# A hand-synchronised, five-engine software pipeline for graph attention with residual and layer norm over eight batches

A Trainium2 kernel in raw Bass, reviewed for correctness before it was run.

## The reference

~~~python
import numpy as np
import jax
import jax.numpy as jnp
def _softmax(x, axis=-1):
    return jax.nn.softmax(x, axis=axis)
def _gelu(x):
    return jax.nn.gelu(x, approximate=True)
def _silu(x):
    return jax.nn.silu(x)
def _sigmoid(x):
    return jax.nn.sigmoid(x)
def _layernorm(x, axis=-1, eps=1e-5):
    m = jnp.mean(x, axis=axis, keepdims=True)
    v = jnp.var(x, axis=axis, keepdims=True)
    return (x - m) / jnp.sqrt(v + eps)
def _scatter_add(tgt, idx, src, axis=0):
    return tgt.at[idx].add(src)
def _segment_sum(src, seg, n):
    return jax.ops.segment_sum(src, seg, n)
kernel_name = 'mk_adj_resnorm_d1_adj_512_8ec49c'
def setup_inputs(seed: int = 0):
    np.random.seed(seed)
    _w = jnp.asarray
    def _rec_inputs():
        import jax
        import jax.numpy as jnp
        _gk = jax.random.key(seed)
        x = -0.0002928 + 1 * jax.random.normal(jax.random.fold_in(_gk, 1), (8, 2048, 512), jnp.float32)
        _a = jax.random.bernoulli(jax.random.fold_in(_gk, 2), 0.00390625, (8, 2048, 2048))
        adj = _a.astype(jnp.int32)
        return x, adj
    x, adj = _rec_inputs()
    def _L0_gnn_setup():
        import jax, jax.numpy as jnp
        import numpy as np
        ALPHA = 0.2
        def _leaky(x):
            return jnp.where(x >= 0, x, ALPHA * x)
        key = jax.random.key(seed)
        k1, k2, k3, k4 = jax.random.split(key, 4)
        B, N, F_in, F_out = (4, 2048, 512, 512)
        h = jax.random.normal(k1, (B, N, F_in), dtype=jnp.float32)
        W = jax.random.normal(k2, (F_in, F_out), dtype=jnp.float32) * 0.05
        a = jax.random.normal(k3, (2 * F_out, 1), dtype=jnp.float32) * 0.05
        adj = jax.random.randint(k4, (B, N, N), 0, 2, dtype=jnp.int32)
        return {'h': h, 'W': W, 'a': a, 'adj': adj}
    _L0_gnn_all = _L0_gnn_setup()
    _L0_gnn_in = {k: v for k, v in _L0_gnn_all.items() if k in ('W', 'a', )}
    del _L0_gnn_all
    return {
        "x": x,
        "adj": adj,
        "L0_gnn_W": _L0_gnn_in["W"],
        "L0_gnn_a": _L0_gnn_in["a"],
    }
def reference(x, adj, L0_gnn_W, L0_gnn_a):
    import jax
    import jax.numpy as jnp
    def _L0_gnn_ref(h, W, a, adj):
        import jax, jax.numpy as jnp
        import numpy as np
        ALPHA = 0.2
        def _leaky(x):
            return jnp.where(x >= 0, x, ALPHA * x)
        F_out = W.shape[1]
        Wh = jnp.matmul(h, W)
        Wh_sg = jax.lax.stop_gradient(Wh)
        a1 = a[:F_out, 0]
        a2 = a[F_out:, 0]
        s_i = Wh_sg @ a1
        s_j = Wh_sg @ a2
        e = _leaky(s_i[:, :, None] + s_j[:, None, :])
        e = jnp.where(adj > 0, e, jnp.float32(-9000000000000000.0))
        attention = jax.nn.softmax(e, axis=1)
        h_prime = jnp.einsum('bij,bjf->bif', attention, Wh)
        return _leaky(h_prime)
    x = _layernorm(x + _L0_gnn_ref(x, L0_gnn_W, L0_gnn_a, adj), axis=-1)
    return x
_drawn_inputs = setup_inputs
def setup_inputs(seed=0):
    import zlib
    import numpy as np
    out = dict(_drawn_inputs(seed))
    spreads = {}
    factors = {}
    for name, (base, spread) in spreads.items():
        noise = np.random.default_rng([zlib.crc32(name.encode()), seed]).standard_normal(out[name].shape)
        drawn = base * np.exp(spread * noise) if base else spread * noise
        out[name] = jnp.asarray(drawn.astype(out[name].dtype))
    for name, factor in factors.items():
        out[name] = (out[name] * factor).astype(out[name].dtype)
    return out
~~~

## The kernel

A first version; none has passed the check yet.

The kernel computes a column-softmax graph attention layer, adds the input back and normalises each row, all in raw Bass with explicit semaphores. Partitions hold j and the free axis holds i, so the softmax runs along the free axis. The adjacency is turned into a bf16 additive mask and transposed on TensorE, and fp32 products are rebuilt from fp16 high and low halves. Each step works on tiles four to nine steps ahead, so loads, mask casts, scores, projections and output rows overlap, and the next batch's row sums and scales are prepared during the current batch.

~~~python
import concourse.bass as bass
from concourse import mybir
from contextlib import ExitStack
def graph_attention_resnorm(nc, x, adj, w, a, out):
    f32, f16, bf16, i32 = mybir.dt.float32, mybir.dt.float16, mybir.dt.bfloat16, mybir.dt.int32
    ALU, ACT, AX = mybir.AluOpType, mybir.ActivationFunctionType, mybir.AxisListType
    P = 128
    B, N, D = x.shape
    KT = D // P
    STEPS = N // P
    GT = 4
    GROUPS = STEPS // GT
    IT = STEPS // GT
    PAIR = 2
    CHUNKS = 4
    CR = STEPS // CHUNKS
    CS = CHUNKS // PAIR
    XS = 2
    RING = 4
    ALPHA = 0.2
    EPS = 1e-5
    RISE = 1 / ALPHA - 1
    MASKED = -float(2 ** 53)
    SHIFT = 10.0
    TOP = float(2 ** 14)
    TINY = 1e-30
    CAST, TURN, RECT, SCORE, SPLIT = 8, 6, 6, 5, 4
    x_rows = x.rearrange("b (t p) d -> b t p d", p=P)
    out_rows = out.rearrange("b (t p) d -> b p t d", p=P)
    adj_rows = adj.rearrange("b (t p) j -> b p t j", p=P)
    w_rows = w.rearrange("(t p) f -> p t f", p=P)
    a_rows = a.rearrange("(s f) o -> s (f o)", s=2)
    ctx = ExitStack()
    with ctx:
        def sb(name, shape, dt=f32):
            return ctx.enter_context(nc.sbuf_tensor(name, shape, dt))
        def pb(name, shape, dt=f32):
            return ctx.enter_context(nc.psum_tensor(name, shape, dt))
        def sem(name):
            return ctx.enter_context(nc.semaphore(name))
        adj_sb = sb("adj_sb", [P, RING, CR, PAIR * P], i32)
        mask = sb("mask", [P, 2, STEPS, PAIR * P], bf16)
        score = sb("score", [P, 2, N])
        prob_hi = sb("prob_hi", [P, 2 * GT, N], f16)
        prob_lo = sb("prob_lo", [P, 2 * GT, N], f16)
        val_hi = sb("val_hi", [P, 2 * GT, D], f16)
        val_lo = sb("val_lo", [P, 2 * GT, D], f16)
        acc = sb("acc", [P, STEPS, D])
        x_sb = sb("x_sb", [P, 2, D])
        xstat = sb("xstat", [P, 2, D])
        xres = sb("xres", [P, 2, D])
        hrect = sb("hrect", [P, 2, D])
        xt_hi = sb("xt_hi", [P, 2, KT * P], f16)
        xt_lo = sb("xt_lo", [P, 2, KT * P], f16)
        w_hi = sb("w_hi", [P, KT, D], f16)
        w_lo = sb("w_lo", [P, KT, D], f16)
        wa = sb("wa", [P, 2, D])
        si = sb("si", [P, N])
        si_next = sb("si_next", [P, N])
        diag = sb("diag", [P, GT, P])
        ident = sb("ident", [P, P])
        ident_b = sb("ident_b", [P, P], bf16)
        ones = sb("ones", [P, P])
        junk_d = sb("junk_d", [P, 2, D], bf16)
        junk_a = sb("junk_a", [P, 2, D], bf16)
        s1 = sb("s1", [P, STEPS])
        s2_next = sb("s2_next", [P, STEPS])
        s2 = sb("s2", [P, STEPS])
        l1 = sb("l1", [P, STEPS])
        small = sb("small", [P, 16])
        l1max, xmax, xinv, xscale_next, unscale_next = (small[:, c:c + 1] for c in range(5))
        xscale, unscale_cur, unscale_neg, unscale_pos = (small[:, c:c + 1] for c in range(5, 9))
        wmax, wtop, winv, wscale, wunit = (small[:, c:c + 1] for c in range(9, 14))
        peak = sb("peak", [P, 2])
        negm = sb("negm", [P, 2])
        colsum = sb("colsum", [P, 2])
        inv = sb("inv", [P, 2])
        wacol = sb("wacol", [P, 2 * KT])
        bn = sb("bn", [P, IT, 6])
        mv = sb("mv", [P, IT, 2])
        vareps = sb("vareps", [P, IT])
        rstd = sb("rstd", [P, IT])
        half = sb("half", [P, IT])
        w_sb = acc[:, 0:KT, :]
        w_scaled = acc[:, KT:2 * KT, :]
        a_sb = acc[:, 2 * KT:2 * KT + 2, :]
        turned = pb("turned", [P, N], bf16)
        proj = pb("proj", [P, D])
        aux = pb("aux", [P, D])
        main = [pb(f"main{k}", [P, D]) for k in range(IT)]
        start_in = sem("start_in")
        adj_in = [sem(f"adj_in{k}") for k in range(RING)]
        x_in = [sem(f"x_in{k}") for k in range(2)]
        xstat_in = [sem(f"xstat_in{k}") for k in range(2)]
        xres_in = [sem(f"xres_in{k}") for k in range(2)]
        stored = [sem(f"stored{k}") for k in range(GT)]
        const_made = sem("const_made")
        setup_vec = sem("setup_vec")
        wa_part = sem("wa_part")
        setup_act = sem("setup_act")
        setup_pe = sem("setup_pe")
        cast_done = sem("cast_done")
        turn_done = sem("turn_done")
        score_done = sem("score_done")
        rect_done = sem("rect_done")
        leaky_done = sem("leaky_done")
        negm_done = sem("negm_done")
        exp_done = sem("exp_done")
        phi_done = sem("phi_done")
        plo_done = sem("plo_done")
        inv_done = sem("inv_done")
        xt_done = sem("xt_done")
        xhi_done = sem("xhi_done")
        xlo_done = sem("xlo_done")
        proj_done = sem("proj_done")
        vhi_done = sem("vhi_done")
        vlo_done = sem("vlo_done")
        main_done = sem("main_done")
        freed_act = sem("freed_act")
        freed_vec = sem("freed_vec")
        hrect_done = sem("hrect_done")
        hscaled_done = sem("hscaled_done")
        hleaky_done = sem("hleaky_done")
        resid_done = sem("resid_done")
        bn_part = sem("bn_part")
        bn_done = sem("bn_done")
        rstd_part = sem("rstd_part")
        rstd_done = sem("rstd_done")
        norm_done = sem("norm_done")
        sums_vec = sem("sums_vec")
        sums_act = sem("sums_act")
        diag_done = sem("diag_done")
        spread_done = sem("spread_done")
        spread_read = sem("spread_read")
        scale_part = sem("scale_part")
        scale_done = sem("scale_done")
        switched = sem("switched")
        unscale_done = sem("unscale_done")
        passed = sem("passed")
        block = ctx.enter_context(nc.Block())
        def wait(eng, s, b, per_batch, count):
            v = b * per_batch + count
            if not isinstance(v, int) or v > 0:
                eng.wait_ge(s, v)
        def part(eng):
            eng.sem_inc(passed, 1)
        def real(b, l, ahead):
            return not isinstance(b, int) or 0 <= STEPS * b + l + ahead < STEPS * B
        def run(eng, step):
            for l in range(STEPS - CAST - 1, STEPS):
                step(-1, l)
            with eng.Fori(0, B - 1) as b:
                for l in range(STEPS):
                    step(b, l)
            for l in range(STEPS):
                step(B - 1, l)
        def place(b, l):
            return b + l // STEPS, l % STEPS
        @block.sync
        def _(sp):
            sp.dma_start(w_sb, w_rows).then_inc(start_in, 16)
            sp.dma_start(a_sb, a_rows.rearrange("s (o f) -> o s f", o=1).to_broadcast([P, 2, D])).then_inc(start_in, 16)
            def load_stat(b, t):
                wait(sp, sums_vec, b, 2 * STEPS, 2 * (t - 1))
                part(sp)
                wait(sp, sums_act, b, STEPS, t - 1)
                part(sp)
                sp.dma_start(xstat[:, t % 2, :], x_rows[b, t, :, :]).then_inc(xstat_in[t % 2], 16)
            def step(b, l):
                if b != B - 1 if isinstance(b, int) else True:
                    if not isinstance(b, int) and l < STEPS // XS or (isinstance(b, int) and b >= 0 and l < STEPS // XS):
                        for t in range(XS * l, XS * l + XS):
                            load_stat(b + 1, t)
                if real(b, l, CAST + 1):
                    pb_, pt = place(b, l + CAST + 1)
                    for c in range(CS):
                        k = CS * pt + c
                        r, ck = pt // PAIR, CS * (pt % PAIR) + c
                        wait(sp, cast_done, pb_, CS * STEPS, k - RING + 1)
                        part(sp)
                        sp.dma_start(
                            adj_sb[:, k % RING, :, :],
                            adj_rows[pb_, :, CR * ck:CR * ck + CR, r * PAIR * P:(r + 1) * PAIR * P],
                        ).then_inc(adj_in[k % RING], 16)
                if real(b, l, TURN):
                    pb_, pt = place(b, l + TURN)
                    wait(sp, xt_done, pb_, STEPS, pt - 1)
                    part(sp)
                    sp.dma_start(x_sb[:, pt % 2, :], x_rows[pb_, pt, :, :]).then_inc(x_in[pt % 2], 16)
                if isinstance(b, int) and b < 0:
                    return
                if l >= STEPS - GT:
                    t = l - (STEPS - GT)
                    for it in range(IT * t, IT * t + IT):
                        wait(sp, resid_done, b, STEPS, max(it - 1, 0))
                        part(sp)
                        sp.dma_start(xres[:, it % 2, :], x_rows[b, it, :, :]).then_inc(xres_in[it % 2], 16)
                    if t:
                        store(b, t - 1)
                    if t == GT - 1:
                        store(b, t)
            def store(b, t):
                wait(sp, norm_done, b, STEPS, IT * t + IT)
                part(sp)
                sp.dma_start(out_rows[b, :, IT * t:IT * t + IT, :], acc[:, IT * t:IT * t + IT, :]).then_inc(stored[t], 16)
            for t in range(STEPS):
                load_stat(0, t)
            run(sp, step)
            for t in range(GT):
                sp.wait_ge(stored[t], 16 * B)
        @block.gpsimd
        def _(pool):
            nc.gpsimd.memset(ident[:, :], 0.0).then_inc(const_made, 1)
            nc.gpsimd.memset(ones[:, :], 1.0).then_inc(const_made, 1)
            nc.gpsimd.memset(half[:, :], -0.5).then_inc(const_made, 1)
            pool.wait_ge(const_made, 3)
            nc.gpsimd.affine_select(out=ident[:, :], in_=ident[:, :], compare_op=ALU.not_equal, fill=1.0,
                                    base=0, pattern=[[-1, P]], channel_multiplier=1).then_inc(const_made, 1)
            pool.wait_ge(const_made, 4)
            nc.gpsimd.tensor_copy(ident_b[:, :], ident[:, :]).then_inc(const_made, 1)
            def step(b, l):
                if real(b, l, CAST):
                    pb_, pt = place(b, l + CAST)
                    r = pt // PAIR
                    wait(pool, turn_done, pb_, STEPS, PAIR * (r - 1))
                    for c in range(CS):
                        k = CS * pt + c
                        ck = CS * (pt % PAIR) + c
                        wait(pool, adj_in[k % RING], pb_, 16 * CS * STEPS // RING, 16 * (k // RING + 1))
                        part(pool)
                        nc.gpsimd.tensor_scalar(mask[:, r % 2, CR * ck:CR * ck + CR, :], adj_sb[:, k % RING, :, :],
                                                0.0, MASKED, ALU.is_le, ALU.mult).then_inc(cast_done, 1)
                if real(b, l, RECT):
                    pb_, pt = place(b, l + RECT)
                    wait(pool, rect_done, pb_, STEPS, pt + 1)
                    nc.gpsimd.tensor_tensor(score[:, pt % 2, :], score[:, pt % 2, :], si[:, :], ALU.add).then_inc(leaky_done, 1)
                if isinstance(b, int) and b < 0:
                    return
                if l >= STEPS - GT:
                    t = l - (STEPS - GT)
                    if t:
                        deviations(b, t - 1)
                    for it in range(IT * t, IT * t + IT):
                        wait(pool, hscaled_done, b, STEPS, it + 1)
                        nc.gpsimd.tensor_tensor(acc[:, it, :], acc[:, it, :], hrect[:, it % 2, :], ALU.add).then_inc(hleaky_done, 1)
                        wait(pool, hleaky_done, b, STEPS, it + 1)
                        wait(pool, xres_in[it % 2], b, 16 * STEPS // 2, 16 * (it // 2 + 1))
                        nc.gpsimd.tensor_tensor(acc[:, it, :], acc[:, it, :], xres[:, it % 2, :], ALU.add).then_inc(resid_done, 1)
                    if t == GT - 1:
                        deviations(b, t)
            def deviations(b, t):
                wait(pool, bn_done, b, GT, t + 1)
                part(pool)
                nc.gpsimd.tensor_scalar(vareps[:, :], mv[:, :, 1], EPS, None, ALU.add).then_inc(rstd_part, 1)
                wait(pool, rstd_part, b, GT, t + 1)
                wait(pool, norm_done, b, STEPS, IT * t)
                nc.gpsimd.tensor_tensor(rstd[:, :], vareps[:, :], half[:, :], ALU.pow).then_inc(rstd_done, 1)
            run(pool, step)
        @block.scalar
        def _(act):
            act.wait_ge(setup_vec, 7)
            nc.scalar.activation(w_scaled, w_sb, ACT.Copy, scale=wscale).then_inc(setup_act, 1)
            act.wait_ge(setup_act, 1)
            nc.scalar.activation(w_hi[:, :, :], w_scaled, ACT.Copy).then_inc(setup_act, 1)
            for s in range(2):
                act.wait_ge(setup_pe, 2 + s)
                nc.scalar.activation(wa[:, s, :], aux[:, :], ACT.Copy).then_inc(setup_act, 1)
            def sum_tile(b, t):
                wait(act, xstat_in[t % 2], b, 16 * STEPS // 2, 16 * (t // 2 + 1))
                wait(act, sums_act, b, STEPS, t - 1)
                nc.scalar.activation(junk_a[:, t % 2, :], xstat[:, t % 2, :], ACT.Abs, accum_out=l1[:, t:t + 1]).then_inc(sums_act, 1)
            def diagonals(b, k):
                wait(act, sums_vec, b, 2 * STEPS, 2 * (GT * k + GT))
                for t in range(GT):
                    last = nc.scalar.activation(diag[:, t, :], ident[:, :], ACT.Copy, scale=s1[:, GT * k + t:GT * k + t + 1])
                last.then_inc(diag_done, 1)
            def take_spread(b, k):
                wait(act, spread_done, b, GROUPS + 1, k + 1)
                nc.scalar.activation(si_next[:, GT * P * k:GT * P * (k + 1)], aux[:, :], ACT.Copy).then_inc(spread_read, 1)
            def diagonal_of_max(b):
                wait(act, scale_part, b, 4, 1)
                nc.scalar.activation(diag[:, 0, :], ident[:, :], ACT.Copy, scale=l1max).then_inc(diag_done, 1)
            def rectify(b, l):
                pb_, pt = place(b, l + RECT)
                wait(act, plo_done, pb_, STEPS, pt - 1)
                wait(act, switched, pb_, 1, 1)
                nc.scalar.activation(score[:, pt % 2, :], si[:, :], ACT.Relu, bias=s2[:, pt:pt + 1],
                                     scale=RISE).then_inc(rect_done, 1)
            def exponential(b, l):
                pb_, pt = place(b, l + SCORE)
                q = pt % 2
                wait(act, score_done, pb_, STEPS, pt + 1)
                nc.scalar.activation(negm[:, q:q + 1], peak[:, q:q + 1], ACT.Copy, scale=-1.0, bias=SHIFT).then_inc(negm_done, 1)
                wait(act, negm_done, pb_, STEPS, pt + 1)
                wait(act, inv_done, pb_, STEPS, pt - 1)
                nc.scalar.activation(score[:, q, :], score[:, q, :], ACT.Exp, bias=negm[:, q:q + 1],
                                     accum_out=colsum[:, q:q + 1]).then_inc(exp_done, 1)
            def split_prob(b, l):
                pb_, pt = place(b, l + SPLIT)
                wait(act, exp_done, pb_, STEPS, pt + 1)
                wait(act, main_done, pb_, IT * STEPS, IT * GT * (pt // GT - 1))
                nc.scalar.activation(prob_hi[:, pt % (2 * GT), :], score[:, pt % 2, :], ACT.Copy).then_inc(phi_done, 1)
            def split_value(b, l):
                pb_, pt = place(b, l + SPLIT)
                wait(act, inv_done, pb_, STEPS, pt + 1)
                wait(act, proj_done, pb_, STEPS, pt + 1)
                nc.scalar.activation(val_hi[:, pt % (2 * GT), :], proj[:, :], ACT.Copy,
                                     scale=inv[:, pt % 2:pt % 2 + 1]).then_inc(vhi_done, 1)
            def split_x(b, l):
                pb_, pt = place(b, l + SCORE)
                wait(act, xt_done, pb_, STEPS, pt + 1)
                wait(act, proj_done, pb_, STEPS, pt - 1)
                nc.scalar.activation(xt_hi[:, pt % 2, :], aux[:, :], ACT.Copy, scale=xscale).then_inc(xhi_done, 1)
            def keep_first(b, it):
                wait(act, main_done, b, IT * STEPS, it + 1)
                wait(act, stored[it // IT], b, 16, 0)
                nc.scalar.activation(acc[:, it, :], main[it % IT][:, :], ACT.Copy).then_inc(freed_act, 1)
            def scale_rows(b, it):
                wait(act, freed_vec, b, (GROUPS - 1) * STEPS, IT + (GROUPS - 2) * STEPS + it + 1)
                wait(act, hleaky_done, b, STEPS, max(it - 1, 0))
                if it == 0:
                    wait(act, unscale_done, b, 1, 1)
                nc.scalar.activation(hrect[:, it % 2, :], acc[:, it, :], ACT.Relu, scale=unscale_pos).then_inc(hrect_done, 1)
                wait(act, hrect_done, b, STEPS, it + 1)
                nc.scalar.activation(acc[:, it, :], acc[:, it, :], ACT.Copy, scale=unscale_neg).then_inc(hscaled_done, 1)
            def step(b, l):
                before = isinstance(b, int) and b < 0
                follows = not isinstance(b, int) or 0 <= b < B - 1
                g, t = l // GT, l % GT
                def rows(k):
                    if before:
                        return
                    if g == 0:
                        keep_first(b, IT * t + k)
                    if g == GROUPS - 1:
                        scale_rows(b, IT * t + k)
                if real(b, l, SPLIT):
                    split_prob(b, l)
                rows(0)
                if real(b, l, SPLIT):
                    split_value(b, l)
                if real(b, l, SCORE):
                    exponential(b, l)
                rows(1)
                if follows and l < STEPS // XS:
                    for q in range(XS * l, XS * l + XS):
                        sum_tile(b + 1, q)
                if follows and l % 2 == 0 and 2 <= l <= 2 * GROUPS:
                    take_spread(b + 1, l // 2 - 1)
                if real(b, l, SCORE):
                    split_x(b, l)
                rows(2)
                if follows and l % 2 == 1 and l < 2 * GROUPS:
                    diagonals(b + 1, l // 2)
                if follows and l == 2 * GROUPS:
                    diagonal_of_max(b + 1)
                if real(b, l, RECT):
                    rectify(b, l)
                rows(3)
            for t in range(STEPS):
                sum_tile(0, t)
            for k in range(GROUPS):
                diagonals(0, k)
                take_spread(0, k)
            diagonal_of_max(0)
            run(act, step)
        @block.tensor
        def _(pe):
            def spread(n):
                return nc.tensor.matmul(aux[:, 0:n], ones[:, :], diag[:, 0:n // P, :], start=True, stop=True)
            pe.wait_ge(const_made, 5)
            pe.wait_ge(setup_vec, 2)
            spread(P).then_inc(setup_pe, 1)
            for s in range(2):
                pe.wait_ge(setup_vec, 8 + s)
                if s:
                    pe.wait_ge(setup_act, 2 + s)
                spread(KT * P).then_inc(setup_pe, 1)
            pe.wait_ge(setup_act, 4)
            def spread_sums(b, k):
                wait(pe, diag_done, b, GROUPS + 1, k + 1)
                spread(P if k == GROUPS else GT * P).then_inc(spread_done, 1)
            def turn_mask(b, l):
                pb_, pt = place(b, l + TURN)
                wait(pe, cast_done, pb_, CS * STEPS, CHUNKS * (pt // PAIR + 1))
                wait(pe, score_done, pb_, STEPS, pt)
                c = (pt % PAIR) * P
                for i in range(STEPS):
                    last = nc.tensor.transpose(turned[:, i * P:(i + 1) * P], mask[:, (pt // PAIR) % 2, i, c:c + P], ident_b[:, :])
                last.then_inc(turn_done, 1)
            def turn_x(b, l):
                pb_, pt = place(b, l + SCORE)
                wait(pe, x_in[pt % 2], pb_, 16 * STEPS // 2, 16 * (pt // 2 + 1))
                wait(pe, xlo_done, pb_, STEPS, pt)
                for k in range(KT):
                    last = nc.tensor.transpose(aux[:, k * P:(k + 1) * P], x_sb[:, pt % 2, k * P:(k + 1) * P], ident[:, :])
                last.then_inc(xt_done, 1)
            def project(b, l):
                pb_, pt = place(b, l + SPLIT)
                wait(pe, xlo_done, pb_, STEPS, pt + 1)
                wait(pe, vlo_done, pb_, STEPS, pt)
                terms = [(xt_hi, w_hi), (xt_hi, w_lo), (xt_lo, w_hi)]
                for k in range(KT):
                    for n, (l_, r_) in enumerate(terms):
                        last = nc.tensor.matmul(proj[:, :], l_[:, pt % 2, k * P:(k + 1) * P], r_[:, k, :],
                                                start=(k == 0 and n == 0), stop=(k == KT - 1 and n == 2))
                last.then_inc(proj_done, 1)
            def rows(b, l, k):
                g, t = l // GT, l % GT
                it = IT * t + k
                first = 2 * GT * 0 + GT * (g % 2)
                if g == 0 and t == 0:
                    wait(pe, freed_vec, b, (GROUPS - 1) * STEPS, k + 1)
                elif g == 0 or (g == 1 and t == 0):
                    wait(pe, freed_act, b, STEPS, IT * l + k - IT + 1)
                else:
                    wait(pe, freed_vec, b, (GROUPS - 1) * STEPS, IT + IT * l + k - IT + 1 - STEPS)
                for j in range(GT):
                    if it == 0:
                        wait(pe, plo_done, b, STEPS, GT * g + j + 1)
                        wait(pe, vlo_done, b, STEPS, GT * g + j + 1)
                    ph = prob_hi[:, first + j, it * P:(it + 1) * P]
                    pl = prob_lo[:, first + j, it * P:(it + 1) * P]
                    nc.tensor.matmul(main[k][:, :], ph, val_hi[:, first + j, :], start=(j == 0), stop=False)
                    nc.tensor.matmul(main[k][:, :], ph, val_lo[:, first + j, :], start=False, stop=False)
                    last = nc.tensor.matmul(main[k][:, :], pl, val_hi[:, first + j, :], start=False, stop=(j == GT - 1))
                last.then_inc(main_done, 1)
            def step(b, l):
                before = isinstance(b, int) and b < 0
                follows = not isinstance(b, int) or 0 <= b < B - 1
                if real(b, l, SPLIT):
                    project(b, l)
                if follows and l % 2 == 0 and 2 <= l <= 2 * GROUPS:
                    spread_sums(b + 1, l // 2 - 1)
                if not before:
                    rows(b, l, 0)
                if follows and l == 2 * GROUPS + 1:
                    spread_sums(b + 1, GROUPS)
                if real(b, l, TURN):
                    turn_mask(b, l)
                if not before:
                    rows(b, l, 1)
                if follows and l % 2 == 0 and 2 <= l <= 2 * GROUPS:
                    wait(pe, spread_read, b + 1, GROUPS + 1, l // 2)
                if follows and l == 2 * GROUPS + 1:
                    wait(pe, spread_read, b + 1, GROUPS + 1, GROUPS + 1)
                if real(b, l, SCORE):
                    turn_x(b, l)
                if not before:
                    rows(b, l, 2)
                    rows(b, l, 3)
            for k in range(GROUPS + 1):
                spread_sums(0, k)
                wait(pe, spread_read, 0, GROUPS + 1, k + 1)
            run(pe, step)
        @block.vector
        def _(dve):
            dve.sem_inc(freed_vec, IT)
            dve.wait_ge(start_in, 32)
            nc.vector.tensor_reduce(wmax, w_sb, AX.XY, ALU.max, apply_absolute_value=True).then_inc(setup_vec, 1)
            dve.wait_ge(const_made, 5)
            dve.wait_ge(setup_vec, 1)
            nc.vector.tensor_scalar(diag[:, 0, :], ident[:, :], wmax, None, ALU.mult).then_inc(setup_vec, 1)
            dve.wait_ge(setup_pe, 1)
            nc.vector.reduce_max(wtop, aux[:, 0:P], AX.X).then_inc(setup_vec, 1)
            dve.wait_ge(setup_vec, 3)
            nc.vector.tensor_scalar(wtop, wtop, TINY, None, ALU.max).then_inc(setup_vec, 1)
            dve.wait_ge(setup_vec, 4)
            nc.vector.tensor_scalar(wunit, wtop, 1.0 / TOP ** 2, None, ALU.mult).then_inc(setup_vec, 1)
            nc.vector.reciprocal(winv, wtop).then_inc(setup_vec, 1)
            dve.wait_ge(setup_vec, 6)
            nc.vector.tensor_scalar(wscale, winv, TOP, None, ALU.mult).then_inc(setup_vec, 1)
            for s in range(2):
                for k in range(KT):
                    wait(dve, wa_part, 0, 0, s * KT + k - 1)
                    nc.vector.tensor_tensor_reduce(
                        out=junk_d[:, k % 2, :], in0=w_sb[:, k, :], in1=a_sb[:, s, :], scale=1.0, scalar=0.0,
                        op0=ALU.mult, op1=ALU.add, accum_out=wacol[:, s * KT + k:s * KT + k + 1]).then_inc(wa_part, 1)
            dve.wait_ge(wa_part, 2 * KT)
            for s in range(2):
                if s:
                    dve.wait_ge(setup_pe, 2)
                for k in range(KT):
                    last = nc.vector.tensor_scalar(diag[:, k, :], ident[:, :], wacol[:, s * KT + k:s * KT + k + 1],
                                                   None, ALU.mult)
                last.then_inc(setup_vec, 1)
            dve.wait_ge(setup_act, 2)
            nc.vector.tensor_tensor(w_lo[:, :, :], w_scaled, w_hi[:, :, :], ALU.subtract).then_inc(setup_vec, 1)
            dve.wait_ge(setup_vec, 10)
            dve.wait_ge(setup_act, 4)
            def sum_tile(b, t):
                wait(dve, xstat_in[t % 2], b, 16 * STEPS // 2, 16 * (t // 2 + 1))
                for side, sums in enumerate((s1, s2_next)):
                    wait(dve, sums_vec, b, 2 * STEPS, 2 * t + side - 1 if t else 0)
                    nc.vector.tensor_tensor_reduce(
                        out=junk_d[:, side, :], in0=xstat[:, t % 2, :], in1=wa[:, side, :], scale=1.0, scalar=0.0,
                        op0=ALU.mult, op1=ALU.add, accum_out=sums[:, t:t + 1]).then_inc(sums_vec, 1)
            def largest_sum(b):
                wait(dve, sums_act, b, STEPS, STEPS)
                nc.vector.reduce_max(l1max, l1[:, :], AX.X).then_inc(scale_part, 1)
            def scales(b):
                wait(dve, spread_done, b, GROUPS + 1, GROUPS + 1)
                nc.vector.reduce_max(xmax, aux[:, 0:P], AX.X).then_inc(spread_read, 1)
                wait(dve, spread_read, b, GROUPS + 1, GROUPS + 1)
                nc.vector.tensor_scalar(xmax, xmax, TINY, None, ALU.max).then_inc(scale_part, 1)
                wait(dve, scale_part, b, 4, 2)
                nc.vector.reciprocal(xinv, xmax).then_inc(scale_part, 1)
                nc.vector.tensor_scalar(unscale_next, xmax, wunit, None, ALU.mult).then_inc(scale_part, 1)
                wait(dve, scale_part, b, 4, 4)
                nc.vector.tensor_scalar(xscale_next, xinv, TOP, None, ALU.mult).then_inc(scale_done, 1)
            def take_unscale(b):
                wait(dve, hscaled_done, b, STEPS, 0)
                nc.vector.tensor_scalar(unscale_neg, unscale_cur, ALPHA, None, ALU.mult)
                nc.vector.tensor_scalar(unscale_pos, unscale_cur, 1 - ALPHA, None, ALU.mult).then_inc(unscale_done, 1)
            def switch(b):
                wait(dve, leaky_done, b, STEPS, 0)
                wait(dve, xhi_done, b, STEPS, 0)
                wait(dve, scale_done, b, 1, 1)
                wait(dve, spread_read, b, GROUPS + 1, GROUPS + 1)
                nc.vector.tensor_copy(si[:, :], si_next[:, :])
                nc.vector.tensor_scalar(s2[:, :], s2_next[:, :], RISE, None, ALU.mult)
                nc.vector.tensor_copy(unscale_cur, unscale_next)
                nc.vector.tensor_copy(xscale, xscale_next).then_inc(switched, 1)
                wait(dve, switched, b, 1, 1)
            def mask_score(b, l):
                pb_, pt = place(b, l + SCORE)
                q = pt % 2
                wait(dve, turn_done, pb_, STEPS, pt + 1)
                wait(dve, leaky_done, pb_, STEPS, pt + 1)
                part(dve)
                nc.vector.tensor_tensor_reduce(
                    out=score[:, q, :], in0=turned[:, :], in1=score[:, q, :], scale=ALPHA, scalar=-3.0e38,
                    op0=ALU.add, op1=ALU.max, accum_out=peak[:, q:q + 1]).then_inc(score_done, 1)
            def low_prob(b, l):
                pb_, pt = place(b, l + SPLIT)
                wait(dve, phi_done, pb_, STEPS, pt + 1)
                nc.vector.tensor_tensor(prob_lo[:, pt % (2 * GT), :], score[:, pt % 2, :], prob_hi[:, pt % (2 * GT), :],
                                        ALU.subtract).then_inc(plo_done, 1)
            def invert(b, l):
                pb_, pt = place(b, l + SPLIT)
                wait(dve, exp_done, pb_, STEPS, pt + 1)
                wait(dve, vlo_done, pb_, STEPS, pt - 1)
                nc.vector.reciprocal(inv[:, pt % 2:pt % 2 + 1], colsum[:, pt % 2:pt % 2 + 1]).then_inc(inv_done, 1)
            def low_value(b, l):
                pb_, pt = place(b, l + SPLIT)
                wait(dve, vhi_done, pb_, STEPS, pt + 1)
                nc.vector.scalar_tensor_tensor(
                    out=val_lo[:, pt % (2 * GT), :], in0=proj[:, :], scalar=inv[:, pt % 2:pt % 2 + 1],
                    in1=val_hi[:, pt % (2 * GT), :], op0=ALU.mult, op1=ALU.subtract).then_inc(vlo_done, 1)
            def low_x(b, l):
                pb_, pt = place(b, l + SCORE)
                wait(dve, xhi_done, pb_, STEPS, pt + 1)
                nc.vector.scalar_tensor_tensor(
                    out=xt_lo[:, pt % 2, :], in0=aux[:, :], scalar=xscale, in1=xt_hi[:, pt % 2, :],
                    op0=ALU.mult, op1=ALU.subtract).then_inc(xlo_done, 1)
            def add_rows(b, l, k):
                g, t = l // GT, l % GT
                it = IT * t + k
                wait(dve, main_done, b, IT * STEPS, IT * l + k + 1)
                if g == 1:
                    wait(dve, freed_act, b, STEPS, it + 1)
                else:
                    wait(dve, freed_vec, b, (GROUPS - 1) * STEPS, IT + (g - 2) * STEPS + it + 1)
                nc.vector.tensor_tensor(acc[:, it, :], main[k][:, :], acc[:, it, :], ALU.add).then_inc(freed_vec, 1)
            def moments(b, t):
                for k in range(IT):
                    wait(dve, resid_done, b, STEPS, IT * t + k + 1)
                    wait(dve, bn_done, b, GT, t)
                    nc.vector.bn_stats(bn[:, k, :], acc[:, IT * t + k, :]).then_inc(bn_part, 1)
                wait(dve, bn_part, b, STEPS, IT * t + IT)
                wait(dve, rstd_part, b, GT, t)
                part(dve)
                for k in range(IT):
                    last = nc.vector.bn_aggr(mv[:, k, :], bn[:, k, :])
                last.then_inc(bn_done, 1)
            def normalise(b, t):
                wait(dve, rstd_done, b, GT, t + 1)
                for k in range(IT):
                    it = IT * t + k
                    nc.vector.tensor_scalar(acc[:, it, :], acc[:, it, :], mv[:, k, 0:1], rstd[:, k:k + 1],
                                            ALU.subtract, ALU.mult).then_inc(norm_done, 1)
            def step(b, l):
                before = isinstance(b, int) and b < 0
                follows = not isinstance(b, int) or 0 <= b < B - 1
                g, t = l // GT, l % GT
                def rows(k):
                    if not before and g > 0:
                        add_rows(b, l, k)
                if real(b, l, SCORE):
                    mask_score(b, l)
                rows(0)
                if real(b, l, SPLIT):
                    invert(b, l)
                    low_prob(b, l)
                    low_value(b, l)
                rows(1)
                if follows and l < STEPS // XS:
                    for q in range(XS * l, XS * l + XS):
                        sum_tile(b + 1, q)
                    if l == STEPS // XS - 1:
                        largest_sum(b + 1)
                if real(b, l, SCORE):
                    low_x(b, l)
                if l == STEPS - RECT and not before:
                    take_unscale(b)
                if l == STEPS - RECT and real(b, l, RECT):
                    switch(b + 1)
                rows(2)
                if follows and l == 2 * GROUPS + 1:
                    scales(b + 1)
                last_group = not before and g == GROUPS - 1
                if last_group and t:
                    moments(b, t - 1)
                rows(3)
                if last_group and t:
                    normalise(b, t - 1)
                if last_group and t == GT - 1:
                    moments(b, t)
                    normalise(b, t)
            for t in range(STEPS):
                sum_tile(0, t)
            largest_sum(0)
            scales(0)
            run(dve, step)
_INS = ["x", "adj", "L0_gnn_W", "L0_gnn_a"]
def kernel(**inputs):
    import numpy as np
    import concourse.bacc as bacc
    from concourse.bass_utils import run_bass_kernel_spmd
    nc = bacc.Bacc("TRN2", target_bir_lowering=False, num_devices=1,
                   dynamic_dma_scratch_size=1024)
    arrays, args = {}, []
    for name in _INS:
        v = np.ascontiguousarray(inputs[name])
        arrays[f"in_{name}"] = v
        args.append(nc.dram_tensor(f"in_{name}", v.shape, mybir.dt.from_np(v.dtype), kind="ExternalInput").ap())
    shape = inputs["x"].shape
    args.append(nc.dram_tensor("out_y", shape, mybir.dt.float32, kind="ExternalOutput").ap())
    graph_attention_resnorm(nc, *args)
    r = run_bass_kernel_spmd(nc, [arrays], core_ids=[0])
    return r.results[0]["out_y"]
~~~

## The check

The check is the build for the chip, then a run in the instruction-level simulator with its race detector on. The run must end, and the outputs must be finite and agree with the reference within bounds. The ways it can end:

A. it passes
B. a data race: two accesses to the same memory (SBUF, PSUM or DRAM) that nothing orders, a PSUM bank conflict among them
C. a semaphore race: a wait that different increments can meet, or an increment or clear that is not ordered with a wait and can change what the wait sees
D. deadlock or hang: instructions wait on each other for ever, whether the build finds the cycle, the simulator stops, or the run times out
E. NaN or inf turns up in an output or on the way
F. wrong values: finite, but they differ from the reference by more than the check allows
G. a read of memory that was never written or still holds another tile's data, or an access out of bounds
H. the build refuses the kernel: no space, an operand or instruction that the hardware rules do not allow, or a check of the builder such as low-precision accumulation
I. the chip stops the program with an error

## The review, before the run

Constants: STEPS=16, GROUPS=4, CAST/TURN/RECT/SCORE/SPLIT = 8/6/6/5/4.

**Space.** SBUF comes to about 221,000 bytes per partition, against 224 KiB less the 1,024-byte scratch. PSUM is `turned` 2 banks + `proj` 1 + `aux` 1 + `main` 4 = 8. About 58 semaphores. Safe.

**DMA rings.** `adj_in`, `x_in`, `xstat_in` and `xres_in` have one semaphore per slot. Each reload waits for that slot's last consumer, for example `cast_done` >= k-3 for a ring of 4. Safe.

**Score, prob and value buffers.**
- `rectify` waits `plo_done` >= T-1.
- `exponential` waits `inv_done` >= T-1.
- `split_prob` waits for group g-2 through `main_done`.
- `project` waits `vlo_done` >= T.

All safe.

**`main` banks.** `freed_vec` starts at 4 and gains 48 per batch. The wait value 4l+k-15 equals the count after the previous use of that bank. Safe.

**Numerics.**
- Dropping 0.2·s_j is legal, because it is constant along i.
- In a fully masked column -2^53 swallows the score, every exponent is 0 and the weights are uniform, as in the reference.
- Peak weights are e^10, within fp16.

**`aux`, the least trusted place.** One bank serves the x transposes and the spread sums, so PE must wait for each reader before writing it again.

For k=0..3 (l=2,4,6,8) the reader is ScalarE. `take_spread` comes before `split_x` in its step, so PE's wait is met and `turn_x` follows. Safe.

The fifth spread (the maximum) is at l = 2*GROUPS+1 = 9, and its reader is VectorE. Take b=0, l=9:
- PE issues `spread_sums(b + 1, GROUPS)`, then `turn_mask` and row 1. It then executes `wait(pe, spread_read, b + 1, GROUPS + 1, GROUPS + 1)`, which needs 10. Only after that comes `turn_x`, tile 14.
- `spread_read` holds 5 from the prologue plus 4 from `take_spread(1, 0..3)`, so 9. The tenth increment is the `reduce_max` in `scales(b + 1)`.
- VectorE runs `low_x(b, l)` for tile 14 before `scales`. `low_x` waits `xhi_done` >= 15.
- ScalarE's `split_x` for tile 14 waits `xt_done` >= 15.
- PE reached `xt_done` = 14 with tile 13 at l=8. The fifteenth increment is the `turn_x` behind PE's own wait.

So PE waits on VectorE, VectorE on ScalarE and ScalarE on PE. `rows(2)` on VectorE also precedes `scales` and needs PE's row 2, which is likewise behind `turn_x`. The Trainium skill's architecture overview says each engine has its own instruction stream and that engines synchronise only through semaphores. Nothing can move `scales` ahead of `low_x`. The prologue's copy is harmless, because no `low_x` stands before `scales(0)`.

**A second cycle waits at l=12.**
- ScalarE `rows(2)` calls `scale_rows(b, 2)`, which waits `hleaky_done` >= 16b+1.
- GpSimd increments that only after its own `wait(pool, rect_done, pb_, STEPS, pt + 1)`, which needs 16b+19.
- ScalarE's `rectify` for that tile stands after `rows(2)`, so only 16b+18 is there.

Fixing the first cycle alone would not let the run end.

**Races before l=9.**
- Setup reuses `acc` for the weights. The first `keep_first` is ordered after those reads through `main_done`.
- `diag` rewrites follow `setup_pe` or `spread_done`.
- `si` and `xscale` are rewritten behind `leaky_done` and `xhi_done`, and readers wait `switched`.
- `spread_read` is incremented by two engines, but PE's waits force the order.
- `passed` is never waited on.

No race found, and no read of unwritten memory.

**Build doubts.** GpSimd `tensor_tensor` with `ALU.pow`, the 3-D moving operand `diag[:, 0:n // P, :]` against a 2-D output, and `tensor_tensor_reduce` with a bf16 `out` cannot be closed from the text. They are the main alternative.

Chances: A 1%, B 3%, C 2%, D 86%, E 1%, F 1%, G 1%, H 5%, I 0%.

Forecast: D.

## The result

The version deadlocked.

~~~text
DeadlockException: Deadlock detected!
simulate(): machine quiescent with 7 timeline(s) still parked — deadlock:
  core 0 I-1240: parked on SemWait { wait: SyncWait { sync_type: semaphore, id: 123, ant_name: Some("rect_done"), wait_mode: sem_ge_reg, wait_value: None, wait_reg: Some("Pool_tmp_1237") }, receive_overhead_ns: 35 }
  core 0 I-1243: parked on DeviceAcquire { device: Engine { engine: Pool, component: WAIT_STAGE }, role: OTHER, parts: DeviceParts { mask: 65535, mode: 0 } }
  core 0 I-2219: parked on SemWait { wait: SyncWait { sync_type: semaphore, id: 130, ant_name: Some("xt_done"), wait_mode: sem_ge_reg, wait_value: None, wait_reg: Some("Activation_tmp_2211") }, receive_overhead_ns: 4 }
  core 0 I-4024: parked on SemWait { wait: SyncWait { sync_type: semaphore, id: 152, ant_name: Some("spread_read"), wait_mode: sem_ge_reg, wait_value: None, wait_reg: Some("PE_tmp_3985") }, receive_overhead_ns: 12 }
  core 0 I-6624: parked on SemWait { wait: SyncWait { sync_type: semaphore, id: 131, ant_name: Some("xhi_done"), wait_mode: sem_ge_reg, wait_value: None, wait_reg: Some("DVE_tmp_6544") }, receive_overhead_ns: 7 }
  core 0 I-6626: parked on DeviceAcquire { device: Engine { engine: DVE, component: WAIT_STAGE }, role: OTHER, parts: DeviceParts { mask: 65535, mode: 0 } }
  core 0 I-700: parked on SemWait { wait: SyncWait { sync_type: semaphore, id: 130, ant_name: Some("xt_done"), wait_mode: sem_ge_reg, wait_value: None, wait_reg: Some("SP_tmp_211") }, receive_overhead_ns: 0 }
  Core 0: PE waits for ACT, ACT waits for PE.
  The program has branches, so an instruction said to be still to come may never run.
  Core 0: PE is stuck at I-4024 (RegisterAlu, just before kernel.py:396): spread_read (Sem152) is 9 and must be >= 10. ACT I-1953 (Activation, kernel.py:279) adds 1 on each pass of its loop, and ACT is stuck in that loop at I-2219; 4 more instructions would add to it.
  Core 0: ACT is stuck at I-2219 (EventSemaphore, just before kernel.py:313): xt_done (Sem130) is 14 and must be >= 15. PE I-3097 (Matmult, kernel.py:396) adds 1 on each pass of its loop, and PE is stuck in that loop at I-4024; 26 more instructions would add to it.
  Core 0: SP is stuck at I-700 (EventSemaphore, just before kernel.py:189): xt_done (Sem130) is 14 and must be >= 15. PE I-3097 (Matmult, kernel.py:396) adds 1 on each pass of its loop, and PE is stuck in that loop at I-4024; 26 more instructions would add to it.
[cut]
~~~

## The repair

A later version passed the same check. Against the failing version:

~~~diff
--- before.py
+++ after.py
@@ -349,13 +349,13 @@
                     take_spread(b + 1, l // 2 - 1)
                 if real(b, l, SCORE):
                     split_x(b, l)
+                if real(b, l, RECT):
+                    rectify(b, l)
                 rows(2)
                 if follows and l % 2 == 1 and l < 2 * GROUPS:
                     diagonals(b + 1, l // 2)
                 if follows and l == 2 * GROUPS:
                     diagonal_of_max(b + 1)
-                if real(b, l, RECT):
-                    rectify(b, l)
                 rows(3)
             for t in range(STEPS):
                 sum_tile(0, t)
@@ -515,6 +515,8 @@
             def switch(b):
                 wait(dve, leaky_done, b, STEPS, 0)
                 wait(dve, xhi_done, b, STEPS, 0)
+                wait(dve, xlo_done, b, STEPS, 0)
+                wait(dve, unscale_done, b, 1, 0)
                 wait(dve, scale_done, b, 1, 1)
                 wait(dve, spread_read, b, GROUPS + 1, GROUPS + 1)
                 nc.vector.tensor_copy(si[:, :], si_next[:, :])
@@ -599,6 +601,8 @@
                         sum_tile(b + 1, q)
                     if l == STEPS // XS - 1:
                         largest_sum(b + 1)
+                if follows and l == 2 * GROUPS + 1:
+                    scales(b + 1)
                 if real(b, l, SCORE):
                     low_x(b, l)
                 if l == STEPS - RECT and not before:
@@ -606,8 +610,6 @@
                 if l == STEPS - RECT and real(b, l, RECT):
                     switch(b + 1)
                 rows(2)
-                if follows and l == 2 * GROUPS + 1:
-                    scales(b + 1)
                 last_group = not before and g == GROUPS - 1
                 if last_group and t:
                     moments(b, t - 1)
~~~

## Which parts matter

Each of these was run through the same check:

- only the part of the repair at lines 352 to 352 (from `rows(2)`) of the failing version: failed with a data race ("RaceCondition: Single-core race (core 0) / WRITE(score) without proper synchronization with prior op WRITE(score) which is Activation instruction #42, but this WRITE is only synchronized with Activation instructions through #41. / Prior Instruction I-1714 : ACT Activation wait:S[switched]>=1 out=[dt.float32@score_set:[[4096, 128], [1, 2048]]] in=[dt.float32@si_set:[[2048, 128], [1, 2048]], dt.float32@s2_set:[[16, 128], [1, 1]], 4, 0] func=ActivationFunctionType.Relu  update:S[rect_done]++1")
- only the part of the repair at lines 602 to 602 (from `if real(b, l, SCORE):`) of the failing version: failed with a data race ("RaceCondition: Single-core race (core 0) / READ(small) without proper synchronization with prior op WRITE(small) which is DVE instruction #287, but this READ is only synchronized with DVE instructions through #283. / Prior Instruction I-6652 : DVE TensorReduce wait:S[spread_done]>=R[DVE_tmp_6625] out=[dt.float32@small_set+1:[[16, 128], [1, 1]]] in=[dt.float32@aux_set:[[512, 128], [1, 128]]] op=AluOpType.max axis=AxisListType.X  update:S[spread_read]++1")
- the repair without its part at lines 357 to 358 (from `if real(b, l, RECT):`) of the failing version: failed with a data race ("RaceCondition: Single-core race (core 0) / WRITE(score) without proper synchronization with prior op WRITE(score) which is Activation instruction #42, but this WRITE is only synchronized with Activation instructions through #41. / Prior Instruction I-1714 : ACT Activation wait:S[switched]>=1 out=[dt.float32@score_set:[[4096, 128], [1, 2048]]] in=[dt.float32@si_set:[[2048, 128], [1, 2048]], dt.float32@s2_set:[[16, 128], [1, 1]], 4, 0] func=ActivationFunctionType.Relu  update:S[rect_done]++1")
- the repair without its part at lines 518 to 518 (from `wait(dve, scale_done, b, 1, 1)`) of the failing version: failed with a data race ("RaceCondition: Single-core race (core 0) / WRITE(small) without proper synchronization with prior op READ(small) which is DVE instruction #297, but this WRITE is only synchronized with DVE instructions through #291. / Prior Instruction I-6687 : DVE TensorScalarPtr out=[dt.float32@small_set+8:[[16, 128], [1, 1]]] in=[dt.float32@small_set+6:[[16, 128], [1, 1]], 0.8] op0=AluOpType.mult reverse0=False op1=AluOpType.bypass reverse1=False apply_transpose=False is_tensor_scalar_addr=False is_scalar_tensor_tensor=False is_tensor_tensor_scan=False negate_second_o")
- the repair without its part at lines 609 to 610 (from `if follows and l == 2 * GROUPS + 1:`) of the failing version: failed with a data race ("RaceCondition: Single-core race (core 0) / READ(small) without proper synchronization with prior op WRITE(small) which is DVE instruction #287, but this READ is only synchronized with DVE instructions through #283. / Prior Instruction I-6652 : DVE TensorReduce wait:S[spread_done]>=R[DVE_tmp_6625] out=[dt.float32@small_set+1:[[16, 128], [1, 1]]] in=[dt.float32@aux_set:[[512, 128], [1, 128]]] op=AluOpType.max axis=AxisListType.X  update:S[spread_read]++1")
- only the part of the repair at lines 357 to 358 (from `if real(b, l, RECT):`) of the failing version: deadlocked, as before

## Why

The stall is at `l == 2 * GROUPS + 1`, that is l=9, on the first trip of the loop (b=0). Three engines take part, in this code order.

- **PE** issues `spread_sums(b + 1, GROUPS)`, then `turn_mask` and row 1. Next comes `wait(pe, spread_read, b + 1, GROUPS + 1, GROUPS + 1)`, and only then `turn_x`.
- **VectorE** runs `low_x(b, l)`, then `rows(2)`, and only then `scales(b + 1)`. `scales` holds the `reduce_max` that increments `spread_read`.
- **ScalarE** runs `split_x`, whose completion raises `xhi_done`.

**Counts.** The prologue leaves `spread_read` at 5: four from `take_spread(0, k)` and one from `scales(0)`. `take_spread(1, 0..3)` at l=2, 4, 6 and 8 brings it to 9. PE needs (0+1)·5+5 = 10, as in "spread_read (Sem152) is 9 and must be >= 10".

The tile at l=9 is 9+5 = 14. `split_x` therefore needs `xt_done` >= 15, and PE has turned tiles 0 to 13: "xt_done (Sem130) is 14 and must be >= 15".

So `turn_x` stands behind PE's wait, `split_x` needs `turn_x`, `low_x` needs `split_x`, and `scales`, which would free PE, stands behind `low_x`.

The summary "PE waits for ACT, ACT waits for PE" leaves out the middle. ScalarE's four increments for this round are already in the 9, and the next one in code order is VectorE's. The list of parked timelines shows VectorE on `xhi_done`. SP (`xt_done`) and Pool (`rect_done`) are only held up behind the cycle.

**What cures it.** Calling `scales` before `low_x` and deleting the later call removes this cycle. Everything before the new place depends only on PE work issued before PE's wait. Moving `scales` only ahead of `rows(2)` would not do, since `low_x` would still precede it.

The run with only the insertion shows this cycle gone. `scales` is then called twice, and the second call's wait on `spread_read` is already met by the first, so `xmax` is read unordered. The message's #283 and #287 fit this count: the first call's `unscale_next` write is #283, then `xscale_next`, `low_x` and row 2, then the second `reduce_max` at #287. VectorE had therefore passed `low_x`. The run that keeps the old call fails the same way.

**Moving `rectify` before `rows(2)`** answers a second cycle that the code shows at l=12. There, in ScalarE's code, `scale_rows(b, 2)` stands before `rectify` and waits `hleaky_done` >= 16b+1. In Pool's code, the wait `rect_done` >= 16b+19 stands before the addition that raises `hleaky_done`. No run isolates this. The two runs that call `rectify` twice race on `score`, and the run that only deletes it can never raise `rect_done`. The VectorE move alone, with the old call deleted, is not run.

**The two waits in `switch`** have nothing to do with the deadlock. They close a race one step further on that the stall hid. Without them the copy into `unscale_cur` races with `take_unscale`'s read of it (#297, ordered only through #291).

Counting back from #297, `unscale_neg` is #296 and `low_x` is #295, both past #291. The `xlo_done` wait orders `low_x`'s read of `xscale` before the copy that overwrites it. No run removes that wait alone.

## On a chip

It would hang on a chip too, because the three waits can never be met whatever the timing. This rests on the code's order, and on the Trainium skill's page on debugging hangs, which lists an unsatisfiable set of semaphore waits among the causes of a kernel hang.

## The review in hindsight

The review was right in letter and cause. The deciding step was to write out PE, VectorE and ScalarE in code order at l=9 and count `spread_read` as 5+4=9 against 10 and `xt_done` as 14 against 15. The tool printed the same numbers. The review also saw that `scales` sat behind both `low_x` and `rows(2)`.

The second cycle at l=12 agrees with the repair's move of `rectify`, but no run isolates it.

There is one real flaw: "`si` and `xscale` are rewritten behind `leaky_done` and `xhi_done`, and readers wait `switched`." This took ScalarE to be the only reader of `xscale`. VectorE's `low_x` also reads it (`scalar=xscale`), and `take_unscale` reads `unscale_cur` immediately before `switch` overwrites it. No semaphore wait orders either read. The run without the two new waits shows the `unscale_cur` race. It comes at l=10, after the stall, so the forecast stood, but looking up every reader of what `switch` writes would have shown it.

## What to carry to other kernels

When one engine waits in mid-step for another to read a shared buffer, list everything the reader does before that read, and check that none of it needs work the waiter issues after its wait. Do this for each reader separately: here the four rounds read by ScalarE got through and the fifth, read by VectorE, did not. When a call is moved, delete the old one, since a doubled call here met its own stale semaphore counts and raced. A deadlock also hides races further on, so check every reader of an overwritten value, those on the writing engine included.
